# Later placement of the next-chunk transpose and turn matmuls within the TensorE step, and a reordered factor in the row-store wait

A Trainium2 kernel in raw Bass, reviewed for correctness before it was run.

## The reference

~~~python
import numpy as np
import jax
import jax.numpy as jnp
def _softmax(x, axis=-1):
    return jax.nn.softmax(x, axis=axis)
def _gelu(x):
    return jax.nn.gelu(x, approximate=True)
def _silu(x):
    return jax.nn.silu(x)
def _sigmoid(x):
    return jax.nn.sigmoid(x)
def _layernorm(x, axis=-1, eps=1e-05):
    m = jnp.mean(x, axis=axis, keepdims=True)
    v = jnp.var(x, axis=axis, keepdims=True)
    return (x - m) / jnp.sqrt(v + eps)
def _scatter_add(tgt, idx, src, axis=0):
    return tgt.at[idx].add(src)
def _segment_sum(src, seg, n):
    return jax.ops.segment_sum(src, seg, n)
kernel_name = 'mk_dlrm_tower_d1_rec_r8_845043'
def setup_inputs(seed: int=0):
    np.random.seed(seed)
    _w = jnp.asarray
    def _rec_inputs():
        import jax
        import jax.numpy as jnp
        _tk = jax.random.key(seed)
        dense_ctx = jax.random.normal(jax.random.fold_in(_tk, 190), (512, 16), jnp.float32)
        ids = jnp.stack([jax.random.randint(jax.random.fold_in(_tk, 200 + f), (512,), 0, v, jnp.int32) for f, v in enumerate([1000, 1000, 1250, 1000, 1000, 125000, 125000, 1000, 1000, 125000, 12500, 125000, 1250, 1000, 12500, 1000, 1250, 125000, 12500, 125000, 1000, 1000, 1000, 1000, 1000, 1000, 1000, 125000, 1000, 12500, 1250, 1000, 125000, 1000, 1250, 125000, 12500, 1250, 1250])], axis=1)
        tbl_0 = 0.05 * jax.random.normal(jax.random.fold_in(_tk, 500 + 0), (1000, 16), jnp.float32)
        tbl_1 = 0.05 * jax.random.normal(jax.random.fold_in(_tk, 500 + 1), (1000, 16), jnp.float32)
        tbl_2 = 0.05 * jax.random.normal(jax.random.fold_in(_tk, 500 + 2), (1250, 16), jnp.float32)
        tbl_3 = 0.05 * jax.random.normal(jax.random.fold_in(_tk, 500 + 3), (1000, 16), jnp.float32)
        tbl_4 = 0.05 * jax.random.normal(jax.random.fold_in(_tk, 500 + 4), (1000, 16), jnp.float32)
        tbl_5 = 0.05 * jax.random.normal(jax.random.fold_in(_tk, 500 + 5), (125000, 16), jnp.float32)
        tbl_6 = 0.05 * jax.random.normal(jax.random.fold_in(_tk, 500 + 6), (125000, 16), jnp.float32)
        tbl_7 = 0.05 * jax.random.normal(jax.random.fold_in(_tk, 500 + 7), (1000, 16), jnp.float32)
        tbl_8 = 0.05 * jax.random.normal(jax.random.fold_in(_tk, 500 + 8), (1000, 16), jnp.float32)
        tbl_9 = 0.05 * jax.random.normal(jax.random.fold_in(_tk, 500 + 9), (125000, 16), jnp.float32)
        tbl_10 = 0.05 * jax.random.normal(jax.random.fold_in(_tk, 500 + 10), (12500, 16), jnp.float32)
        tbl_11 = 0.05 * jax.random.normal(jax.random.fold_in(_tk, 500 + 11), (125000, 16), jnp.float32)
        tbl_12 = 0.05 * jax.random.normal(jax.random.fold_in(_tk, 500 + 12), (1250, 16), jnp.float32)
        tbl_13 = 0.05 * jax.random.normal(jax.random.fold_in(_tk, 500 + 13), (1000, 16), jnp.float32)
        tbl_14 = 0.05 * jax.random.normal(jax.random.fold_in(_tk, 500 + 14), (12500, 16), jnp.float32)
        tbl_15 = 0.05 * jax.random.normal(jax.random.fold_in(_tk, 500 + 15), (1000, 16), jnp.float32)
        tbl_16 = 0.05 * jax.random.normal(jax.random.fold_in(_tk, 500 + 16), (1250, 16), jnp.float32)
        tbl_17 = 0.05 * jax.random.normal(jax.random.fold_in(_tk, 500 + 17), (125000, 16), jnp.float32)
        tbl_18 = 0.05 * jax.random.normal(jax.random.fold_in(_tk, 500 + 18), (12500, 16), jnp.float32)
        tbl_19 = 0.05 * jax.random.normal(jax.random.fold_in(_tk, 500 + 19), (125000, 16), jnp.float32)
        tbl_20 = 0.05 * jax.random.normal(jax.random.fold_in(_tk, 500 + 20), (1000, 16), jnp.float32)
        tbl_21 = 0.05 * jax.random.normal(jax.random.fold_in(_tk, 500 + 21), (1000, 16), jnp.float32)
        tbl_22 = 0.05 * jax.random.normal(jax.random.fold_in(_tk, 500 + 22), (1000, 16), jnp.float32)
        tbl_23 = 0.05 * jax.random.normal(jax.random.fold_in(_tk, 500 + 23), (1000, 16), jnp.float32)
        tbl_24 = 0.05 * jax.random.normal(jax.random.fold_in(_tk, 500 + 24), (1000, 16), jnp.float32)
        tbl_25 = 0.05 * jax.random.normal(jax.random.fold_in(_tk, 500 + 25), (1000, 16), jnp.float32)
        tbl_26 = 0.05 * jax.random.normal(jax.random.fold_in(_tk, 500 + 26), (1000, 16), jnp.float32)
        tbl_27 = 0.05 * jax.random.normal(jax.random.fold_in(_tk, 500 + 27), (125000, 16), jnp.float32)
        tbl_28 = 0.05 * jax.random.normal(jax.random.fold_in(_tk, 500 + 28), (1000, 16), jnp.float32)
        tbl_29 = 0.05 * jax.random.normal(jax.random.fold_in(_tk, 500 + 29), (12500, 16), jnp.float32)
        tbl_30 = 0.05 * jax.random.normal(jax.random.fold_in(_tk, 500 + 30), (1250, 16), jnp.float32)
        tbl_31 = 0.05 * jax.random.normal(jax.random.fold_in(_tk, 500 + 31), (1000, 16), jnp.float32)
        tbl_32 = 0.05 * jax.random.normal(jax.random.fold_in(_tk, 500 + 32), (125000, 16), jnp.float32)
        tbl_33 = 0.05 * jax.random.normal(jax.random.fold_in(_tk, 500 + 33), (1000, 16), jnp.float32)
        tbl_34 = 0.05 * jax.random.normal(jax.random.fold_in(_tk, 500 + 34), (1250, 16), jnp.float32)
        tbl_35 = 0.05 * jax.random.normal(jax.random.fold_in(_tk, 500 + 35), (125000, 16), jnp.float32)
        tbl_36 = 0.05 * jax.random.normal(jax.random.fold_in(_tk, 500 + 36), (12500, 16), jnp.float32)
        tbl_37 = 0.05 * jax.random.normal(jax.random.fold_in(_tk, 500 + 37), (1250, 16), jnp.float32)
        tbl_38 = 0.05 * jax.random.normal(jax.random.fold_in(_tk, 500 + 38), (1250, 16), jnp.float32)
        _rk = jax.random.fold_in(_tk, 7)
        W_top1 = 0.0693375 * jax.random.normal(jax.random.fold_in(_tk, 801), (208, 512), jnp.float32)
        W_top2 = 0.0441942 * jax.random.normal(jax.random.fold_in(_tk, 802), (512, 256), jnp.float32)
        W_top3 = 0.0625 * jax.random.normal(jax.random.fold_in(_tk, 803), (256, 1), jnp.float32)
        b_top1 = jnp.zeros((512,), jnp.float32)
        b_top2 = jnp.zeros((256,), jnp.float32)
        return (dense_ctx, ids, tbl_0, tbl_1, tbl_2, tbl_3, tbl_4, tbl_5, tbl_6, tbl_7, tbl_8, tbl_9, tbl_10, tbl_11, tbl_12, tbl_13, tbl_14, tbl_15, tbl_16, tbl_17, tbl_18, tbl_19, tbl_20, tbl_21, tbl_22, tbl_23, tbl_24, tbl_25, tbl_26, tbl_27, tbl_28, tbl_29, tbl_30, tbl_31, tbl_32, tbl_33, tbl_34, tbl_35, tbl_36, tbl_37, tbl_38, W_top1, b_top1, W_top2, b_top2, W_top3)
    dense_ctx, ids, tbl_0, tbl_1, tbl_2, tbl_3, tbl_4, tbl_5, tbl_6, tbl_7, tbl_8, tbl_9, tbl_10, tbl_11, tbl_12, tbl_13, tbl_14, tbl_15, tbl_16, tbl_17, tbl_18, tbl_19, tbl_20, tbl_21, tbl_22, tbl_23, tbl_24, tbl_25, tbl_26, tbl_27, tbl_28, tbl_29, tbl_30, tbl_31, tbl_32, tbl_33, tbl_34, tbl_35, tbl_36, tbl_37, tbl_38, W_top1, b_top1, W_top2, b_top2, W_top3 = _rec_inputs()
    def _L0_rec_setup():
        import jax, jax.numpy as jnp
        import numpy as np
        key = jax.random.key(seed)
        k1, k2, k3 = jax.random.split(key, 3)
        B, F0, D = (1024, 39, 16)
        L = 128
        hash_x = jax.random.normal(k1, (B, F0, D), dtype=jnp.float32)
        W0 = jax.random.normal(k2, (F0 * F0, L), dtype=jnp.float32) * 0.05
        W1 = jax.random.normal(k3, (F0 * (L // 2), L), dtype=jnp.float32) * 0.05
        return {'hash_x': hash_x, 'W0': W0, 'W1': W1}
    _L0_rec_all = _L0_rec_setup()
    _L0_rec_in = {k: v for k, v in _L0_rec_all.items() if k in ('W0', 'W1')}
    del _L0_rec_all
    return {'dense_ctx': dense_ctx, 'ids': ids, 'tbl_0': tbl_0, 'tbl_1': tbl_1, 'tbl_2': tbl_2, 'tbl_3': tbl_3, 'tbl_4': tbl_4, 'tbl_5': tbl_5, 'tbl_6': tbl_6, 'tbl_7': tbl_7, 'tbl_8': tbl_8, 'tbl_9': tbl_9, 'tbl_10': tbl_10, 'tbl_11': tbl_11, 'tbl_12': tbl_12, 'tbl_13': tbl_13, 'tbl_14': tbl_14, 'tbl_15': tbl_15, 'tbl_16': tbl_16, 'tbl_17': tbl_17, 'tbl_18': tbl_18, 'tbl_19': tbl_19, 'tbl_20': tbl_20, 'tbl_21': tbl_21, 'tbl_22': tbl_22, 'tbl_23': tbl_23, 'tbl_24': tbl_24, 'tbl_25': tbl_25, 'tbl_26': tbl_26, 'tbl_27': tbl_27, 'tbl_28': tbl_28, 'tbl_29': tbl_29, 'tbl_30': tbl_30, 'tbl_31': tbl_31, 'tbl_32': tbl_32, 'tbl_33': tbl_33, 'tbl_34': tbl_34, 'tbl_35': tbl_35, 'tbl_36': tbl_36, 'tbl_37': tbl_37, 'tbl_38': tbl_38, 'W_top1': W_top1, 'b_top1': b_top1, 'W_top2': W_top2, 'b_top2': b_top2, 'W_top3': W_top3, 'L0_rec_W0': _L0_rec_in['W0'], 'L0_rec_W1': _L0_rec_in['W1']}
def reference(dense_ctx, ids, tbl_0, tbl_1, tbl_2, tbl_3, tbl_4, tbl_5, tbl_6, tbl_7, tbl_8, tbl_9, tbl_10, tbl_11, tbl_12, tbl_13, tbl_14, tbl_15, tbl_16, tbl_17, tbl_18, tbl_19, tbl_20, tbl_21, tbl_22, tbl_23, tbl_24, tbl_25, tbl_26, tbl_27, tbl_28, tbl_29, tbl_30, tbl_31, tbl_32, tbl_33, tbl_34, tbl_35, tbl_36, tbl_37, tbl_38, W_top1, b_top1, W_top2, b_top2, W_top3, L0_rec_W0, L0_rec_W1):
    import jax
    import jax.numpy as jnp
    def _L0_rec_ref(hash_x, W0, W1):
        import jax, jax.numpy as jnp
        import numpy as np
        x0 = hash_x
        B, F0, D = x0.shape
        L = W0.shape[1]
        z0 = jnp.einsum('bid,bjd->bdij', x0, x0).reshape(B, D, F0 * F0)
        cur0 = jax.nn.relu(jnp.einsum('bdk,kl->bld', z0, W0))
        next_h, direct0 = jnp.split(cur0, 2, axis=1)
        Fk = next_h.shape[1]
        z1 = jnp.einsum('bid,bjd->bdij', x0, next_h).reshape(B, D, F0 * Fk)
        cur1 = jax.nn.relu(jnp.einsum('bdk,kl->bld', z1, W1))
        result = jnp.concatenate([direct0, cur1], axis=1)
        return jnp.sum(result, axis=-1)
    e = jnp.stack([tbl_0[ids[:, 0]], tbl_1[ids[:, 1]], tbl_2[ids[:, 2]], tbl_3[ids[:, 3]], tbl_4[ids[:, 4]], tbl_5[ids[:, 5]], tbl_6[ids[:, 6]], tbl_7[ids[:, 7]], tbl_8[ids[:, 8]], tbl_9[ids[:, 9]], tbl_10[ids[:, 10]], tbl_11[ids[:, 11]], tbl_12[ids[:, 12]], tbl_13[ids[:, 13]], tbl_14[ids[:, 14]], tbl_15[ids[:, 15]], tbl_16[ids[:, 16]], tbl_17[ids[:, 17]], tbl_18[ids[:, 18]], tbl_19[ids[:, 19]], tbl_20[ids[:, 20]], tbl_21[ids[:, 21]], tbl_22[ids[:, 22]], tbl_23[ids[:, 23]], tbl_24[ids[:, 24]], tbl_25[ids[:, 25]], tbl_26[ids[:, 26]], tbl_27[ids[:, 27]], tbl_28[ids[:, 28]], tbl_29[ids[:, 29]], tbl_30[ids[:, 30]], tbl_31[ids[:, 31]], tbl_32[ids[:, 32]], tbl_33[ids[:, 33]], tbl_34[ids[:, 34]], tbl_35[ids[:, 35]], tbl_36[ids[:, 36]], tbl_37[ids[:, 37]], tbl_38[ids[:, 38]]], axis=1)
    z = _L0_rec_ref(e, L0_rec_W0, L0_rec_W1)
    z = z.reshape(z.shape[0], -1)
    h = jnp.concatenate([z, dense_ctx], axis=1)
    h = jnp.maximum(h @ W_top1 + b_top1, 0.0)
    h = jnp.maximum(h @ W_top2 + b_top2, 0.0)
    y = h @ W_top3
    return y
_drawn_inputs = setup_inputs
def setup_inputs(seed=0):
    import zlib
    import numpy as np
    out = dict(_drawn_inputs(seed))
    spreads = {'b_top1': (0.0, 0.8), 'b_top2': (0.0, 0.453)}
    factors = {'tbl_0': 8.0,
     'tbl_1': 8.0,
     'tbl_2': 8.0,
     'tbl_3': 8.0,
     'tbl_4': 8.0,
     'tbl_5': 8.0,
     'tbl_6': 8.0,
     'tbl_7': 8.0,
     'tbl_8': 8.0,
     'tbl_9': 8.0,
     'tbl_10': 8.0,
     'tbl_11': 8.0,
     'tbl_12': 8.0,
     'tbl_13': 8.0,
     'tbl_14': 8.0,
     'tbl_15': 8.0,
     'tbl_16': 8.0,
     'tbl_17': 8.0,
     'tbl_18': 8.0,
     'tbl_19': 8.0,
     'tbl_20': 8.0,
     'tbl_21': 8.0,
     'tbl_22': 8.0,
     'tbl_23': 8.0,
     'tbl_24': 8.0,
     'tbl_25': 8.0,
     'tbl_26': 8.0,
     'tbl_27': 8.0,
     'tbl_28': 8.0,
     'tbl_29': 8.0,
     'tbl_30': 8.0,
     'tbl_31': 8.0,
     'tbl_32': 8.0,
     'tbl_33': 8.0,
     'tbl_34': 8.0,
     'tbl_35': 8.0,
     'tbl_36': 8.0,
     'tbl_37': 8.0,
     'tbl_38': 8.0,
     'L0_rec_W1': 8.0}
    for name, (base, spread) in spreads.items():
        noise = np.random.default_rng([zlib.crc32(name.encode()), seed]).standard_normal(out[name].shape)
        drawn = base * np.exp(spread * noise) if base else spread * noise
        out[name] = jnp.asarray(drawn.astype(out[name].dtype))
    for name, factor in factors.items():
        out[name] = (out[name] * factor).astype(out[name].dtype)
    return out
~~~

## The kernel before

This version passed the check below.

~~~python
from contextlib import ExitStack
import numpy as np
import concourse.bass as bass
from concourse import mybir
ALU = mybir.AluOpType
ACT = mybir.ActivationFunctionType
F32 = mybir.dt.float32
BF16 = mybir.dt.bfloat16
I32 = mybir.dt.int32
AX_X = mybir.AxisListType.X
P = 128
R = 64
F = 39
D = 16
B = 512
NF1 = 64
L = 128
PARTS = 3
U = -(-F // 2)
XP = 2 * PARTS * U
XR = 3 * F
BT = B // R
DC = 8
NC = DC * R
Q = D // DC
CH = BT * Q
SHIFTS = F // 2 + 1
T0 = -(-SHIFTS // 3)
T1 = -(-F // 2)
K0 = [F * sum(g + T0 * r < SHIFTS for r in range(3)) for g in range(T0)]
K1 = [NF1 * min(2, F - 2 * t) for t in range(T1)]
RING = 4
ROWS = XR + T0 - 1
STORES = -(-ROWS // F)
UNROLL = 4
SLOTS = UNROLL
GROUP = 4
PER = T0 + T1
GROUPS = T1 // GROUP
H1, H2 = 512, 256
M1, M2 = H1 // P, H2 // P
DENSE = 16
T_AT = 1
TURN_AT = T0
CUR1_SUM_AT, DIRECT_SUM_AT = 3, T0 + 3
H1_AT, H2_AT, Y_AT, H1_DIRECT_AT = 12, 16, 21, 24
LOOPS = (CH - 2) // UNROLL
PART_COLS = [(0, B - R), (B - R, B)]
FIRST_PAIRS = 16
assert T1 % GROUP == 0 and SHIFTS > 2 * T0
def turned(p):
    return (p % F - T0 * (p // F)) % F
def spread_matrix():
    cols = [[turned(p) for p in range(XR)]]
    cols += [[(p + g) % F for p in range(K0[g])] for g in range(T0)]
    m = np.zeros((2, PARTS, U, 1 + T0, 2, 2, P), np.float32)
    for c, picks in enumerate(cols):
        for p, f in enumerate(picks):
            for d in range(2):
                m[d, :, f // 2, c, d, f % 2, p] = 1.0
    return m.reshape(XP, 1 + T0, 4, P)
def tower(nc, ids, table_starts, dense_t, table, spread_c, ident_c, w0a, w0b, w1, wt1, b1, wt2, b2, wt3, out):
    with ExitStack() as ctx:
        def sb(name, shape, dt=F32):
            return ctx.enter_context(nc.sbuf_tensor(name, shape, dt))
        def bank(name):
            return ctx.enter_context(nc.psum_tensor(name, [P, NC], F32))
        def sem(name):
            return ctx.enter_context(nc.semaphore(name))
        ids_sb = sb("ids_sb", [P, BT * U], I32)
        starts_sb = sb("starts_sb", [P, BT * U], I32)
        rows_sb = sb("rows_sb", [P, BT * U], I32)
        spread = sb("spread", [XP, 1 + T0, 4, P], BF16)
        ident = sb("ident", [P, P], BF16)
        w0_ij = sb("w0_ij", [XR, T0, L])
        w0_ji = sb("w0_ji", [XR, T0, L])
        w0_sum = sb("w0_sum", [XR, T0, L])
        w1_sb = sb("w1_sb", [P, T1, L])
        wt1_a = sb("wt1_a", [P, H1])
        wt1_b = sb("wt1_b", [P, H1])
        wt2_sb = sb("wt2_sb", [P, M1, H2])
        wt3_sb = sb("wt3_sb", [P, M2])
        b1_sb = sb("b1_sb", [P, M1])
        b2_sb = sb("b2_sb", [P, M2])
        e = sb("e", [P, BT, U * D])
        rest = sb("rest", [P, D, U])
        x_rows = nc.dram_tensor("x_rows", [SLOTS, ROWS, NC], F32, kind="Internal").ap()
        parts = sb("parts", [P, BT * D, PARTS, U], BF16)
        xp = sb("xp", [XP, 2, NC], BF16)
        x_turned = sb("x_turned", [XR, 2, NC])
        opnd0 = sb("opnd0", [XR, T0, NC])
        opnd1 = sb("opnd1", [P, T1 + GROUP, NC])
        hh = sb("hh", [P, 2, NC])
        prod = sb("prod", [P, RING, NC])
        direct = sb("direct", [P, NC])
        cur1 = sb("cur1", [P, NC])
        direct_q = sb("direct_q", [P, CH, R])
        cur1_q = sb("cur1_q", [P, CH, R])
        zin_a = sb("zin_a", [P, B])
        zin_b = sb("zin_b", [P, B])
        h1_sb = sb("h1_sb", [P, M1, B])
        h2_sb = sb("h2_sb", [P, M2, B])
        y_sb = sb("y_sb", [1, B])
        ring = [bank(f"ring{r}") for r in range(RING)]
        acc0 = bank("acc0")
        acc1 = bank("acc1")
        xt_ps = bank("xt_ps")
        turned_ps = bank("turned_ps")
        h2_ps = [xt_ps, turned_ps]
        ids_in = sem("ids_in")
        spread_in = sem("spread_in")
        ident_in = sem("ident_in")
        w0_in = sem("w0_in")
        w1_in = sem("w1_in")
        mlp_in = sem("mlp_in")
        gathered = [sem(f"gathered{t}") for t in range(BT)]
        gathered_first = sem("gathered_first")
        rows_ready = sem("rows_ready")
        split_step = sem("split_step")
        split_first = sem("split_first")
        split_done = sem("split_done")
        x_stored = sem("x_stored")
        opnd0_in = sem("opnd0_in")
        opnd1_in = [sem(f"opnd1_in{g}") for g in range(GROUPS + 1)]
        zeroed = sem("zeroed")
        w0_ready = sem("w0_ready")
        transposed = sem("transposed")
        xp_ready = sem("xp_ready")
        turned_mm = sem("turned_mm")
        turned_ready = sem("turned_ready")
        spread_done = sem("spread_done")
        prod_ready = sem("prod_ready")
        contracted = sem("contracted")
        h_ready = sem("h_ready")
        cur1_ready = sem("cur1_ready")
        direct_summed = sem("direct_summed")
        cur1_summed = sem("cur1_summed")
        zin_a_ready = sem("zin_a_ready")
        zin_b_ready = sem("zin_b_ready")
        h1_mm = sem("h1_mm")
        h1_ready = sem("h1_ready")
        h2_mm = sem("h2_mm")
        h2_ready = sem("h2_ready")
        y_mm = sem("y_mm")
        y_ready = sem("y_ready")
        stored = sem("stored")
        block = ctx.enter_context(nc.Block())
        FIRST, LAST = (0, -1), (0, CH - 1)
        def chunk(c, more=0):
            return c[0] * UNROLL + (c[1] + more)
        def at(c, where):
            return isinstance(c[0], int) and c == where
        def made(c, k):
            if at(c, FIRST):
                return k
            return c[0] * (UNROLL * PER) + (T0 + c[1] * PER + k - (T0 if at(c, LAST) else 0))
        def place1(parity, t):
            return T1 + t if t < GROUP and parity % 2 else t
        def products(c):
            return range(T0) if at(c, FIRST) else range(T0, PER) if at(c, LAST) else range(PER)
        def split(ops, engine, t, u0, u1, done, before):
            x = e[:, t, u0 * D:u1 * D].rearrange("p (u d) -> p d u", d=D)
            high, middle, low = (parts[:, t * D:(t + 1) * D, k, u0:u1] for k in range(PARTS))
            left = rest[:, :, u0:u1]
            ops.tensor_copy(high, x).then_inc(done, 1)
            engine.wait_ge(done, before + 1)
            ops.tensor_tensor(left, x, high, ALU.subtract).then_inc(done, 1)
            engine.wait_ge(done, before + 2)
            ops.tensor_copy(middle, left).then_inc(done, 1)
            engine.wait_ge(done, before + 3)
            return ops.tensor_tensor(low, left, middle, ALU.subtract)
        def run_steps(engine, step):
            step((0, 0), (0, 1))
            with engine.Fori(0, LOOPS) as i:
                for r in range(1, 1 + UNROLL):
                    step((i, r), (i, r + 1))
            for c in range(1 + LOOPS * UNROLL, CH):
                step((0, c), (0, c + 1) if c + 1 < CH else None)
        def known_after(c, n):
            return not isinstance(c[0], int) or c[1] + n < CH
        @block.sync
        def _(sp):
            sp.dma_start(ids_sb[:, :], ids).then_inc(ids_in, 16)
            sp.dma_start(starts_sb[:, :], table_starts).then_inc(ids_in, 16)
            sp.dma_start(ident[:, :], ident_c).then_inc(ident_in, 16)
            sp.dma_start(spread[:, :, :, :], spread_c).then_inc(spread_in, 16)
            def store(c, more):
                sp.wait_ge(turned_ready, chunk(c, more + 1))
                rows = x_rows[(c[1] + more) % SLOTS]
                for r in range(0, ROWS, F):
                    n = min(F, ROWS - r)
                    sp.dma_start(rows[r:r + n, :], x_turned[0:n, (c[1] + more) % 2, :]
                                 ).then_inc(x_stored, 16)
            def load0(c, more):
                sp.wait_ge(x_stored, STORES * 16 * chunk(c, more + 1))
                rows = x_rows[(c[1] + more) % SLOTS]
                shifted = bass.AP(rows.tensor, rows.offset, [[NC, XR], [NC, T0], [1, NC]])
                sp.dma_start(opnd0[:, :, :], shifted).then_inc(opnd0_in, 16)
            def load1(c, g):
                rows = x_rows[(c[1] + 1) % SLOTS][0:F + 1, :].rearrange("(t h) n -> h t n", h=2)
                for half in range(2):
                    last = min((g + 1) * GROUP, (F - half + 1) // 2) - 1
                    first, end = place1(c[1] + 1, g * GROUP), place1(c[1] + 1, last) + 1
                    sp.dma_start(opnd1[half * NF1:(half + 1) * NF1, first:end, :],
                                 rows[half, g * GROUP:last + 1, :].partition_broadcast(NF1)
                                 ).then_inc(opnd1_in[first // GROUP], 16)
            def step(c, following):
                if known_after(c, 1):
                    load1(c, 0)
                if known_after(c, 2):
                    store(c, 2)
                    load0(c, 2)
                if known_after(c, 1):
                    for g in range(1, GROUPS):
                        sp.wait_ge(prod_ready, made(c, T0 + GROUP * (g + 1)))
                        load1(c, g)
            store(FIRST, 1)
            store(FIRST, 2)
            load0(FIRST, 2)
            for g in range(GROUPS):
                load1(FIRST, g)
            run_steps(sp, step)
            sp.wait_ge(y_ready, len(PART_COLS))
            sp.dma_start(out, y_sb[:, :]).then_inc(stored, 16)
            sp.wait_ge(stored, 16)
        MLP_IN = 8 * 16
        @block.gpsimd
        def _(pool):
            def gather(t):
                for u in range(U):
                    n = R if 2 * u + 1 == F else P
                    at_u = t * U + u
                    pool.indirect_dma_start(
                        out=e[0:n, t, u * D:(u + 1) * D], out_offset=None, in_=table,
                        in_offset=bass.IndirectOffsetOnAxis(ap=rows_sb[0:n, at_u:at_u + 1], axis=0),
                    ).then_inc(gathered_first if t == 0 and u < FIRST_PAIRS else gathered[t], 16)
            pool.wait_ge(ids_in, 32)
            nc.gpsimd.tensor_tensor(rows_sb[:, :], ids_sb[:, :], starts_sb[:, :],
                                    ALU.add).then_inc(rows_ready, 1)
            pool.wait_ge(rows_ready, 1)
            gather(0)
            for t in range(1, BT):
                gather(t)
                pool.wait_ge(gathered[t], 16 * U)
                pool.wait_ge(split_done, t)
                split(nc.gpsimd, pool, t, 0, U, split_step, 3 * (t - 1)).then_inc(split_done, 1)
        @block.tensor
        def _(pe):
            def transpose(c, more):
                n = chunk(c, more)
                pe.wait_ge(split_done, c[0] * (UNROLL // Q) + ((c[1] + more) // Q + 1))
                if not at(c, FIRST) or more != 1:
                    pe.wait_ge(xp_ready, n)
                for j in range(DC // 2):
                    lhs = parts[:, bass.ds(n * DC + 2 * j, 2), :, :].rearrange("p d k u -> p (d k u)")
                    last = nc.tensor.matmul(xt_ps[0:XP, j * P:(j + 1) * P], lhs, ident[:, :],
                                            start=True, stop=True)
                last.then_inc(transposed, 1)
            def pick(to, m, which, slot):
                for d in range(2):
                    for parity in range(2):
                        cols = xp[:, slot, :].rearrange("k (j o b) -> k j o b", o=2, b=R)
                        last = nc.tensor.matmul(
                            to[0:m, :].rearrange("m (j o b) -> m j o b", o=2, b=R)[:, :, d, :],
                            spread[:, which, 2 * d + parity, 0:m], cols[:, :, parity, :],
                            start=(parity == 0), stop=(parity == 1))
                return last
            def turn(c, more):
                pe.wait_ge(xp_ready, chunk(c, more + 1))
                if not at(c, FIRST) or more != 1:
                    pe.wait_ge(turned_ready, chunk(c, more))
                pick(turned_ps, XR, 0, (c[1] + more) % 2).then_inc(turned_mm, 1)
            def spread_first(k):
                pick(ring[k % RING], K0[k], k + 1, 0).then_inc(spread_done, 1)
            def contract(c, k):
                if k == 0 and not at(c, FIRST):
                    pe.wait_ge(h_ready, chunk(c, 1))
                if k == T0 and not at(c, (0, 0)):
                    pe.wait_ge(cur1_ready, chunk(c))
                pe.wait_ge(prod_ready, made(c, k + 1))
                z = prod[:, (k + 1) % RING, :]
                if k < T0:
                    ins = nc.tensor.matmul(acc0[:, :], w0_sum[0:K0[k], k, :], z[0:K0[k], :],
                                           start=(k == 0), stop=(k == T0 - 1))
                else:
                    t = k - T0
                    ins = nc.tensor.matmul(acc1[:, :], w1_sb[0:K1[t], t, :], z[0:K1[t], :],
                                           start=(t == 0), stop=(t == T1 - 1))
                ins.then_inc(contracted, 1)
            def mlp_h1(part, half):
                lo, hi = PART_COLS[part]
                pe.wait_ge(zin_b_ready if half else zin_a_ready, part + 1)
                for m in range(M1):
                    cols = slice(m * P, (m + 1) * P)
                    w, z = ((wt1_a, zin_a), (wt1_b, zin_b))[half]
                    ins = nc.tensor.matmul(ring[m][:, lo:hi], w[:, cols], z[:, lo:hi],
                                           start=(half == 0), stop=(half == 1))
                    if half:
                        ins.then_inc(h1_mm, 1)
            def mlp_h2(part):
                lo, hi = PART_COLS[part]
                for k in range(M1):
                    pe.wait_ge(h1_ready, part * M1 + k + 1)
                    for m in range(M2):
                        ins = nc.tensor.matmul(h2_ps[m][:, lo:hi], wt2_sb[:, k, m * P:(m + 1) * P],
                                               h1_sb[:, k, lo:hi], start=(k == 0), stop=(k == M1 - 1))
                        if k == M1 - 1:
                            ins.then_inc(h2_mm, 1)
            def mlp_y(part):
                lo, hi = PART_COLS[part]
                for m in range(M2):
                    pe.wait_ge(h2_ready, part * M2 + m + 1)
                    ins = nc.tensor.matmul(acc0[0:1, lo:hi], wt3_sb[:, m:m + 1], h2_sb[:, m, lo:hi],
                                           start=(m == 0), stop=(m == M2 - 1))
                ins.then_inc(y_mm, 1)
            def step(c, following):
                for k in products(c):
                    contract(c, k)
                    if known_after(c, 2):
                        if k == T_AT:
                            transpose(c, 2)
                        if k == TURN_AT:
                            turn(c, 2)
                    if at(c, LAST):
                        if k == H1_AT:
                            pe.wait_ge(mlp_in, MLP_IN)
                            pe.wait_ge(h_ready, CH)
                            mlp_h1(0, 0)
                            mlp_h1(0, 1)
                        if k == H2_AT:
                            mlp_h2(0)
                        if k == Y_AT:
                            mlp_y(0)
                        if k == H1_DIRECT_AT:
                            pe.wait_ge(h1_ready, M1)
                            mlp_h1(1, 0)
            pe.wait_ge(ident_in, 16)
            transpose(FIRST, 1)
            pe.wait_ge(spread_in, 16)
            turn(FIRST, 1)
            for k in range(RING):
                spread_first(k)
            transpose(FIRST, 2)
            turn(FIRST, 2)
            pe.wait_ge(w0_ready, 1)
            for k in products(FIRST):
                contract(FIRST, k)
                if k + RING < T0:
                    spread_first(k + RING)
            pe.wait_ge(w1_in, 32)
            run_steps(pe, step)
            mlp_h1(1, 1)
            mlp_h2(1)
            mlp_y(1)
        @block.scalar
        def _(act):
            act.dma_start(w0_ij[:, :, :], w0a).then_inc(w0_in, 16)
            act.dma_start(w0_ji[:, :, :], w0b).then_inc(w0_in, 16)
            whole = F * NF1 // P
            act.dma_start(w1_sb[:, 0:whole, :],
                         w1[0:whole * P, :].rearrange("(t p) l -> p t l", p=P)).then_inc(w1_in, 16)
            act.dma_start(w1_sb[0:K1[-1], whole, :], w1[whole * P:, :]).then_inc(w1_in, 16)
            act.wait_ge(zeroed, 2)
            act.dma_start(wt1_a[0:DENSE, :], wt1[NF1 + L:, :]).then_inc(mlp_in, 16)
            act.dma_start(wt1_a[NF1:P, :], wt1[0:NF1, :]).then_inc(mlp_in, 16)
            act.dma_start(wt1_b[:, :], wt1[NF1:NF1 + L, :]).then_inc(mlp_in, 16)
            act.dma_start(zin_a[0:DENSE, :], dense_t).then_inc(mlp_in, 16)
            act.dma_start(wt2_sb[:, :, :], wt2.rearrange("(m p) n -> p m n", p=P)).then_inc(mlp_in, 16)
            act.dma_start(wt3_sb[:, :], wt3).then_inc(mlp_in, 16)
            act.dma_start(b1_sb[:, :], b1).then_inc(mlp_in, 16)
            act.dma_start(b2_sb[:, :], b2).then_inc(mlp_in, 16)
            def take_xp(c, more):
                act.wait_ge(transposed, chunk(c, more + 1))
                nc.scalar.activation(xp[:, (c[1] + more) % 2, :], xt_ps[0:XP, :],
                                     ACT.Copy).then_inc(xp_ready, 1)
            def take_turned(c, more):
                act.wait_ge(turned_mm, chunk(c, more + 1))
                nc.scalar.activation(x_turned[:, (c[1] + more) % 2, :], turned_ps[0:XR, :],
                                     ACT.Copy).then_inc(turned_ready, 1)
            def take_h(c):
                act.wait_ge(contracted, made(c, T0))
                h = hh[:, (c[1] + 1) % 2, :]
                nc.scalar.activation(h[0:NF1, :], acc0[0:NF1, :], ACT.Relu)
                nc.scalar.activation(h[NF1:P, :], acc0[0:NF1, :], ACT.Relu)
                nc.scalar.activation(direct[NF1:P, :], acc0[NF1:P, :], ACT.Relu).then_inc(h_ready, 1)
            def mlp(part):
                lo, hi = PART_COLS[part]
                act.wait_ge(mlp_in, MLP_IN)
                for m in range(M1):
                    act.wait_ge(h1_mm, part * M1 + m + 1)
                    nc.scalar.activation(h1_sb[:, m, lo:hi], ring[m][:, lo:hi], ACT.Relu,
                                         bias=b1_sb[:, m:m + 1]).then_inc(h1_ready, 1)
                for m in range(M2):
                    act.wait_ge(h2_mm, part * M2 + m + 1)
                    nc.scalar.activation(h2_sb[:, m, lo:hi], h2_ps[m][:, lo:hi], ACT.Relu,
                                         bias=b2_sb[:, m:m + 1]).then_inc(h2_ready, 1)
                act.wait_ge(y_mm, part + 1)
                nc.scalar.activation(y_sb[:, lo:hi], acc0[0:1, lo:hi], ACT.Copy).then_inc(y_ready, 1)
            def step(c, following):
                if at(c, LAST):
                    mlp(0)
                if known_after(c, 2):
                    take_xp(c, 2)
                if known_after(c, 1):
                    take_h(c)
                if known_after(c, 2):
                    take_turned(c, 2)
                act.wait_ge(contracted, made(c, PER))
                nc.scalar.activation(cur1[:, :], acc1[:, :], ACT.Relu).then_inc(cur1_ready, 1)
            take_xp(FIRST, 1)
            take_turned(FIRST, 1)
            take_xp(FIRST, 2)
            take_turned(FIRST, 2)
            take_h(FIRST)
            run_steps(act, step)
            mlp(1)
        @block.vector
        def _(dve):
            def product(c, k):
                if k == 0:
                    dve.wait_ge(turned_ready, chunk(c, 2))
                    if not at(c, FIRST):
                        dve.wait_ge(opnd0_in, 16 * chunk(c, 1))
                if at(c, FIRST):
                    dve.wait_ge(spread_done, k + 1)
                if k == T0:
                    dve.wait_ge(h_ready, chunk(c, 1))
                    dve.wait_ge(opnd1_in[place1(c[1], 0) // GROUP],
                                32 * (c[0] * (UNROLL // 2) + (c[1] // 2 + 1)))
                elif k > T0 and (k - T0) % GROUP == 0:
                    dve.wait_ge(opnd1_in[(k - T0) // GROUP], 32 * chunk(c, 1))
                since = RING - 1 if k + 1 < RING else RING
                if not (at(c, FIRST) and k < since):
                    dve.wait_ge(contracted, made(c, k + 1 - since))
                m = (K0 + K1)[k]
                if k >= T0:
                    x, other = opnd1[:, place1(c[1], k - T0), :], hh[:, c[1] % 2, :]
                else:
                    x = ring[k % RING] if at(c, FIRST) else opnd0[:, k, :]
                    other = x_turned[:, (c[1] + 1) % 2, :]
                nc.vector.tensor_tensor(prod[0:m, (k + 1) % RING, :], x[0:m, :], other[0:m, :],
                                        ALU.mult).then_inc(prod_ready, 1)
            def sum_direct(c):
                dve.wait_ge(h_ready, chunk(c, 2))
                n = chunk(c, 1)
                nc.vector.tensor_reduce(direct_q[NF1:P, bass.ds(n, 1), :].rearrange("p a b -> p (a b)"),
                                        direct[NF1:P, :].rearrange("p (d b) -> p b d", d=DC),
                                        AX_X, ALU.add).then_inc(direct_summed, 1)
            def sum_cur1(c, more):
                dve.wait_ge(cur1_ready, chunk(c, more + 1))
                n = chunk(c, more)
                nc.vector.tensor_reduce(cur1_q[:, bass.ds(n, 1), :].rearrange("p a b -> p (a b)"),
                                        cur1[:, :].rearrange("p (d b) -> p b d", d=DC),
                                        AX_X, ALU.add).then_inc(cur1_summed, 1)
            def zin(to, sums, p0, t0, t1, summed):
                dve.wait_ge(summed, Q * t1)
                dve.wait_ge(mlp_in, MLP_IN)
                return nc.vector.tensor_reduce(
                    to[p0:P, t0 * R:t1 * R].rearrange("p (t b) -> p t b", b=R),
                    sums[p0:P, t0 * Q:t1 * Q, :].rearrange("p (t q) b -> p t b q", q=Q),
                    AX_X, ALU.add)
            def step(c, following):
                for k in products(c):
                    product(c, k)
                    if at(c, FIRST):
                        continue
                    if k == (CUR1_SUM_AT if not at(c, LAST) else T0) and not at(c, (0, 0)):
                        sum_cur1(c, -1)
                    if k == DIRECT_SUM_AT and not at(c, LAST):
                        sum_direct(c)
                    if at(c, (0, CH - 2)) and k == T0 + 8:
                        zin(zin_a, direct_q, NF1, 0, BT - 1, direct_summed).then_inc(zin_a_ready, 1)
                    if at(c, (0, CH - 2)) and k == PER - 1:
                        zin(zin_b, cur1_q, 0, 0, BT - 1, cur1_summed).then_inc(zin_b_ready, 1)
                    if at(c, LAST) and k == T0 + 2:
                        zin(zin_a, direct_q, NF1, BT - 1, BT, direct_summed).then_inc(zin_a_ready, 1)
            nc.vector.memset(wt1_a[:, :], 0.0).then_inc(zeroed, 1)
            nc.vector.memset(zin_a[:, :], 0.0).then_inc(zeroed, 1)
            nc.vector.memset(e[R:P, :, (U - 1) * D:], 0.0).then_inc(zeroed, 1)
            dve.wait_ge(w0_in, 32)
            nc.vector.tensor_tensor(w0_sum[:, :, :], w0_ij[:, :, :], w0_ji[:, :, :],
                                    ALU.add).then_inc(w0_ready, 1)
            dve.wait_ge(gathered_first, 16 * FIRST_PAIRS)
            split(nc.vector, dve, 0, 0, FIRST_PAIRS, split_first, 0)
            dve.wait_ge(gathered[0], 16 * (U - FIRST_PAIRS))
            split(nc.vector, dve, 0, FIRST_PAIRS, U, split_first, 3).then_inc(split_done, 1)
            step(FIRST, None)
            sum_direct(FIRST)
            run_steps(dve, step)
            sum_cur1(LAST, 0)
            zin(zin_b, cur1_q, 0, BT - 1, BT, cur1_summed).then_inc(zin_b_ready, 1)
def layer0_rows():
    ij = np.full((XR, T0), -1)
    ji = np.full((XR, T0), -1)
    for g in range(T0):
        for p in range(K0[g]):
            i, j = turned(p), (p + g) % F
            ij[p, g] = i * F + j
            ji[p, g] = j * F + i if i != j else -1
    return ij, ji
def by_gather(x):
    x = np.concatenate([x, np.zeros((B, 2 * U - F), x.dtype)], axis=1)
    return np.ascontiguousarray(x.reshape(BT, R, U, 2).transpose(3, 1, 0, 2)).reshape(P, BT * U)
def kernel(**inputs):
    import ml_dtypes
    import concourse.bacc as bacc
    from concourse.bass_utils import run_bass_kernel_spmd
    a = {k: np.ascontiguousarray(v) for k, v in inputs.items()}
    w0 = np.concatenate([a["L0_rec_W0"], np.zeros((1, L), np.float32)])
    ij, ji = layer0_rows()
    tables = [a[f"tbl_{f}"] for f in range(F)]
    starts = np.cumsum([0] + [len(t) for t in tables[:-1]]).astype(np.int32)
    arrays = {
        "ids": by_gather(a["ids"]),
        "table_starts": by_gather(np.broadcast_to(starts, (B, F))),
        "dense_t": np.ascontiguousarray(a["dense_ctx"].T),
        "table": np.concatenate(tables),
        "spread_c": spread_matrix().astype(ml_dtypes.bfloat16),
        "ident_c": np.eye(P, dtype=ml_dtypes.bfloat16),
        "w0a": w0[ij],
        "w0b": w0[ji],
        "w1": a["L0_rec_W1"],
        "wt1": a["W_top1"],
        "b1": np.ascontiguousarray(a["b_top1"].reshape(M1, P).T),
        "wt2": a["W_top2"],
        "b2": np.ascontiguousarray(a["b_top2"].reshape(M2, P).T),
        "wt3": np.ascontiguousarray(a["W_top3"].reshape(M2, P).T),
    }
    nc = bacc.Bacc("TRN2", target_bir_lowering=False, num_devices=1)
    t = {k: nc.dram_tensor(k, v.shape, mybir.dt.from_np(v.dtype), kind="ExternalInput").ap()
         for k, v in arrays.items()}
    out = nc.dram_tensor("y", (1, B), F32, kind="ExternalOutput").ap()
    tower(nc, t["ids"], t["table_starts"], t["dense_t"], t["table"], t["spread_c"], t["ident_c"],
          t["w0a"], t["w0b"], t["w1"], t["wt1"], t["b1"], t["wt2"], t["b2"], t["wt3"], out)
    r = run_bass_kernel_spmd(nc, [arrays], core_ids=[0])
    return r.results[0]["y"].reshape(B, 1)
~~~

## The change

Each step contracts layer 0 of chunk c+1 and layer 1 of chunk c, and also prepares chunk c+2 by transposing its split embeddings and spreading them into turned rows. This version moves those two preparation blocks on TensorE from products 1 and 7 to products 13 and 15. They then sit inside the longer layer-1 run and leave the short layer-0 run undisturbed. The store-count wait in `load0` is rewritten with its factors in another order and the same value.

~~~diff
--- before.py
+++ after.py
@@ -39,10 +39,10 @@
 GROUPS = T1 // GROUP
 H1, H2 = 512, 256
 M1, M2 = H1 // P, H2 // P
 DENSE = 16
-T_AT = 1
-TURN_AT = T0
+T_AT = 13
+TURN_AT = 15
 CUR1_SUM_AT, DIRECT_SUM_AT = 3, T0 + 3
 H1_AT, H2_AT, Y_AT, H1_DIRECT_AT = 12, 16, 21, 24
 LOOPS = (CH - 2) // UNROLL
 PART_COLS = [(0, B - R), (B - R, B)]
@@ -191,9 +191,9 @@
                     n = min(F, ROWS - r)
                     sp.dma_start(rows[r:r + n, :], x_turned[0:n, (c[1] + more) % 2, :]
                                  ).then_inc(x_stored, 16)
             def load0(c, more):
-                sp.wait_ge(x_stored, STORES * 16 * chunk(c, more + 1))
+                sp.wait_ge(x_stored, 16 * STORES * chunk(c, more + 1))
                 rows = x_rows[(c[1] + more) % SLOTS]
                 shifted = bass.AP(rows.tensor, rows.offset, [[NC, XR], [NC, T0], [1, NC]])
                 sp.dma_start(opnd0[:, :, :], shifted).then_inc(opnd0_in, 16)
             def load1(c, g):
~~~

## The check

The check is the build for the chip, then a run in the instruction-level simulator with its race detector on. The run must end, and the outputs must be finite and agree with the reference within bounds. The ways it can end:

A. it passes
B. a data race: two accesses to the same memory (SBUF, PSUM or DRAM) that nothing orders, a PSUM bank conflict among them
C. a semaphore race: a wait that different increments can meet, or an increment or clear that is not ordered with a wait and can change what the wait sees
D. deadlock or hang: instructions wait on each other for ever, whether the build finds the cycle, the simulator stops, or the run times out
E. NaN or inf turns up in an output or on the way
F. wrong values: finite, but they differ from the reference by more than the check allows
G. a read of memory that was never written or still holds another tile's data, or an access out of bounds
H. the build refuses the kernel: no space, an operand or instruction that the hardware rules do not allow, or a check of the builder such as low-precision accumulation
I. the chip stops the program with an error

## The review, before the run

Constants: SHIFTS=20, T0=7, T1=20, PER=27, CH=16, STORES=4, RING=4, LOOPS=3. `DIRECT_SUM_AT` stays at T0+3=10. T_AT goes from 1 to 13 and TURN_AT from 7 to 15.

**Safe: `x_stored`.** `16 * STORES * chunk(...)` equals the old product.

**Safe: `xt_ps`.** `transpose(c, 2)` waits `xp_ready >= c+2`, so the previous evacuation is done before the bank is overwritten.

**Safe: `turned_ps`.** `turn(c, 2)` waits `xp_ready >= c+3` for its input and `turned_ready >= c+2` for the bank.

**Safe: `xp` slots.** Slot (c+2)%2 was last read by the turn of chunk c, or in step (0,0) by `spread_first(6)`. That read precedes the new transpose in PE program order, and `take_xp` waits on the transpose.

**Safe: `x_turned` and `opnd0`.** `take_turned(c, 2)` follows `take_h(c)`, which waits `contracted >= made(c, 7)`. The layer-0 products that read the old slot and `opnd0` are therefore finished before the rewrite and the reload.

**Safe: tail.** `known_after(c, 2)` is false for chunks 14 and 15, so `h2_ps` reuse in the MLP does not meet a late transpose. Shapes, dtypes and numerics are untouched.

**Least trusted: the ACT queue order against the new T_AT.** ACT's `step` runs `take_xp(c, 2)`, then `take_h(c)`, then `take_turned(c, 2)`. The first of these waits on the transpose that has just moved, so `h_ready` for this step now also waits on it. The consumers of `h_ready` need checking:

- `contract(c, 0)` waits `h_ready >= c+1`, met by the previous step's `take_h`.
- `product(c, T0)` waits for the same c+1, so it is met too.
- `sum_direct(c)`, issued by DVE after product 10, waits `h_ready >= chunk(c, 2)` = c+2. That needs this step's own `take_h(c)`.

With numbers, for step (0,0):

- After the prologue, `transposed`=2, `xp_ready`=2, `turned_ready`=2, `h_ready`=1, `prod_ready`=7.
- ACT enters the step at `take_xp`, which waits `transposed >= 3`. Only `transpose((0,0), 2)` supplies the third increment, and PE now issues it after `contract(c, 13)`.
- DVE runs products 0 to 10. `opnd0_in`=16 and `opnd1_in[0]`=32 are supplied by the prologue loads, and the `contracted` waits are met as PE follows. `prod_ready` reaches 18.
- DVE then enters `sum_direct`, which waits `h_ready >= 2`. The second increment is at the end of `take_h((0,0))`, behind the blocked `take_xp` in ACT's in-order stream.
- PE finishes contract 10 at `prod_ready >= 18`. Contract 11 waits `prod_ready >= made(c, 12)` = 19, which only DVE's product 11 can supply. Contract 13 would need 21.

The cycle is DVE (`h_ready` 2) → ACT (`transposed` 3) → PE (`prod_ready` 19) → DVE. No other instruction increments these semaphores. SP also stops, in `store((0,0), 2)` at `turned_ready >= 3`, and cannot break the cycle.

With T_AT=1 the transpose needed only product 1, well before product 10, so the old order was sound. The move crosses product 10. The later TURN_AT alone would not close a cycle, because `take_turned` follows `take_h` in ACT.

The stop comes in the first step after the prologue. The prologue is unchanged, and up to the stop the step only omits work, so no new race or wrong value can appear earlier. No operand changes, so there is nothing new for the build to refuse.

Chances: A 2%, B 1%, C 1%, D 94%, E 0.5%, F 0.5%, G 0.5%, H 0.5%, I 0%.

Forecast: D.

## The result

The version deadlocked.

~~~text
DeadlockException: Deadlock detected!
simulate(): machine quiescent with 24 timeline(s) still parked — deadlock:
  core 0 I-1862: parked on SemWait { wait: SyncWait { sync_type: semaphore, id: 129, ant_name: Some("transposed"), wait_mode: sem_ge_imm, wait_value: Some(3), wait_reg: None }, receive_overhead_ns: 8 }
  core 0 I-1864: parked on DeviceAcquire { device: Engine { engine: Activation, component: WAIT_STAGE }, role: OTHER, parts: DeviceParts { mask: 65535, mode: 0 } }
  core 0 I-1865: parked on DeviceAcquire { device: Engine { engine: Activation, component: WAIT_STAGE }, role: OTHER, parts: DeviceParts { mask: 65535, mode: 0 } }
  core 0 I-1866: parked on DeviceAcquire { device: Engine { engine: Activation, component: WAIT_STAGE }, role: OTHER, parts: DeviceParts { mask: 65535, mode: 0 } }
  core 0 I-1868: parked on DeviceAcquire { device: Engine { engine: Activation, component: WAIT_STAGE }, role: OTHER, parts: DeviceParts { mask: 65535, mode: 0 } }
  core 0 I-1870: parked on DeviceAcquire { device: Engine { engine: Activation, component: WAIT_STAGE }, role: OTHER, parts: DeviceParts { mask: 65535, mode: 0 } }
  core 0 I-1872: parked on DeviceAcquire { device: Engine { engine: Activation, component: WAIT_STAGE }, role: OTHER, parts: DeviceParts { mask: 65535, mode: 0 } }
  core 0 I-2064: parked on SemWait { wait: SyncWait { sync_type: semaphore, id: 136, ant_name: Some("h_ready"), wait_mode: sem_ge_imm, wait_value: Some(2), wait_reg: None }, receive_overhead_ns: 7 }
  core 0 I-2066: parked on DeviceAcquire { device: Engine { engine: DVE, component: WAIT_STAGE }, role: OTHER, parts: DeviceParts { mask: 65535, mode: 0 } }
  core 0 I-2886: parked on SemWait { wait: SyncWait { sync_type: semaphore, id: 96, ant_name: Some("barrier_Pool_Activation_PE_DVE_SP_gather"), wait_mode: sem_ge_imm, wait_value: Some(4), wait_reg: None }, receive_overhead_ns: 8 }
  core 0 I-81: parked on SemWait { wait: SyncWait { sync_type: semaphore, id: 132, ant_name: Some("turned_ready"), wait_mode: sem_ge_imm, wait_value: Some(3), wait_reg: None }, receive_overhead_ns: 0 }
  core 0 I-922: parked on DeviceAcquire { device: Engine { engine: PE, component: WAIT_STAGE }, role: OTHER, parts: DeviceParts { mask: 65535, mode: 0 } }
  core 0 I-922: parked on SemWait { wait: SyncWait { sync_type: semaphore, id: 134, ant_name: Some("prod_ready"), wait_mode: sem_ge_imm, wait_value: Some(19), wait_reg: None }, receive_overhead_ns: 29 }
  core 0 I-924: parked on DeviceAcquire { device: Engine { engine: PE, component: WAIT_STAGE }, role: OTHER, parts: DeviceParts { mask: 65535, mode: 0 } }
[cut]
~~~

## The repair

A later version passed the same check. Against the failing version:

~~~diff
--- before.py
+++ after.py
@@ -40,8 +40,8 @@
 H1, H2 = 512, 256
 M1, M2 = H1 // P, H2 // P
 DENSE = 16
-T_AT = 13
-TURN_AT = 15
+T_AT = 10
+TURN_AT = 12
 CUR1_SUM_AT, DIRECT_SUM_AT = 3, T0 + 3
 H1_AT, H2_AT, Y_AT, H1_DIRECT_AT = 12, 16, 21, 24
 LOOPS = (CH - 2) // UNROLL
~~~

## Why

The fault is `T_AT = 13` set against `DIRECT_SUM_AT = T0 + 3`, which is 10. The transpose moved past the product after which VectorE stops for `sum_direct`.

Take step (0,0), the first step after the prologue, and place its instructions in code order on each engine.

- **ScalarE:** `take_xp(c, 2)`, then `take_h(c)`, then `take_turned(c, 2)`. `take_xp` waits `transposed >= chunk(c, 3)` = 3. `take_h` ends with the second increment of `h_ready`; the first came in the prologue.
- **VectorE:** products 0 to 10, then `sum_direct(c)`, then product 11. `sum_direct` waits `h_ready >= chunk(c, 2)` = 2. The prologue gave 7 increments of `prod_ready` and these 11 products bring it to 18.
- **TensorE:** contracts 0 to 10, then contracts 11, 12 and 13, then `transpose(c, 2)`, which gives the third increment of `transposed`. Contract 11 waits `prod_ready >= made(c, 12)` = 7 + 12 = 19.

So ScalarE waits at `take_xp` for the transpose, which TensorE holds behind contract 11. TensorE waits at contract 11 for product 11, which VectorE holds behind `sum_direct`. VectorE waits at `sum_direct` for `h_ready` 2, which ScalarE holds behind `take_xp`. No other engine increments these semaphores, and every later increment stands behind these waits.

The message shows the same three values: `transposed` with `wait_value: Some(3)`, `h_ready` with `wait_value: Some(2)` and `prod_ready` with `wait_value: Some(19)`. The wait on `turned_ready` at 3 fits SP in `store(c, 2)`, where `chunk(c, 3)` = 3. SP is stopped as well but is not part of the cycle. Most of the remaining printed lines are instructions held at the wait stage of ScalarE, VectorE or TensorE.

The repair line that removes the fault is `T_AT = 10`. Contract 10 waits `prod_ready >= made(c, 11)` = 18, and product 10 stands before `sum_direct` on VectorE. TensorE therefore reaches the transpose while VectorE waits, `take_xp` and `take_h` run, and `h_ready` gets its increment.

The same comparison holds in later steps. Contract k needs T0 + 27c + k + 1 products, and VectorE has made T0 + 27c + 11 before `sum_direct`. The transpose may come after contract k only if k is at most 10. The value 10 is the last that fits; 11 would close the cycle again (not run). The cycle is gone from the program, so this is a cure and not a silenced check.

`TURN_AT = 12` is not needed to break this cycle. `take_turned` follows `take_h` on ScalarE, so a late turn does not hold back `h_ready`. By the code, `T_AT = 10` with `TURN_AT = 15` has no such cycle (not run). The passing run does show that a turn after product 10, at 12, passes the check.

The line `16 * STORES * chunk(c, more + 1)` has nothing to do with the fault. It equals the old product, and the repaired version keeps it and passes.

The printed list is cut, so not every parked timeline is visible.

## On a chip

By the code a chip would hang as well, since each of the three waits needs an increment that stands behind another of them in an in-order stream. The Trainium skill's "PSUM — Partial Sum Buffer" page calls the ScalarE and VectorE queues strict FIFO and says matmuls start and complete in program order, and its "Debugging Trainium Hangs" page names unsatisfiable semaphore waits as a cause of hangs. No chip run is shown.

## The review in hindsight

The review was right, and its three wait values are the ones the simulator printed. The deciding step was to look at ScalarE's order rather than at the moved TensorE lines alone: "`h_ready` for this step now also waits on it. The consumers of `h_ready` need checking". Of those consumers it found that only `sum_direct` needs this step's own increment. It then counted `prod_ready` to 18 against contract 11's 19.

It also said that a later TURN_AT alone would not close a cycle. The repair, with the turn still after product 10, agrees with that as far as 12.

One safe line is right but leaves something out. It says of `x_turned` that the layer-0 products reading the old slot are finished because `take_h(c)` waits `made(c, 7)`. Slot c%2, which `take_turned(c, 2)` rewrites, is read by the layer-0 products of step c-1, and the same wait covers them. It is also read by SP's store of chunk c, which the review does not mention. The store is ordered through `x_stored`, `opnd0_in` and the first product of step c, which the wait in `take_h(c)` also covers. The conclusion stands.

## What to carry to other kernels

When a producer is moved later in one engine's stream, list what stands behind its consumer in the consumer's in-order stream, because each of those signals can move later too. For each such signal, find every wait that needs the delayed increment and compare the counts: what the moved instruction now needs against what the waiting engine has issued before it stops. Here that comparison, 19 needed against 18 issued at contract 11, makes contract 10 the last position free of this cycle.
